# A change to a kernel

A Trainium2 kernel in raw Bass. Each change is traced through the code before it is run; then its result is given, and at the end why.

## The inputs

From the reference program:

~~~python
kernel_name = 'mk_flamingo_gated_d2_seqx_r8_b63ef2'
~~~

The reference program's inputs, by name, type and shape:

~~~text
x: float32 [8, 256, 256]
ctx_2048: float32 [8, 64, 256]
g_xattn: float32 [2]
g_ffn: float32 [2]
L0_xattn_Wq: float32 [256, 256]
L0_xattn_Wg: float32 [256, 256]
L0_xattn_bg: float32 [256]
L0_xattn_Wkv: float32 [512, 256]
L0_xattn_Wo: float32 [256, 256]
L0_ffn_router_w: float32 [8, 256]
L0_ffn_w_gate: float32 [8, 256, 176]
L0_ffn_w_up: float32 [8, 256, 176]
L0_ffn_w_down: float32 [8, 176, 256]
L0_ffn_sw_gate: float32 [256, 704]
L0_ffn_sw_up: float32 [256, 704]
L0_ffn_sw_down: float32 [704, 256]
L0_ffn_shared_gate_w: float32 [256]
L1_xattn_Wq: float32 [256, 256]
L1_xattn_bq: float32 [256]
L1_xattn_Wkv: float32 [256, 512]
L1_xattn_bkv: float32 [512]
L1_xattn_Wp: float32 [256, 256]
L1_xattn_bp: float32 [256]
L1_ffn_router_w: float32 [16, 256]
L1_ffn_gate_w: float32 [16, 176, 256]
L1_ffn_up_w: float32 [16, 176, 256]
L1_ffn_down_w: float32 [16, 256, 176]
L1_ffn_shared_gate_w: float32 [704, 256]
L1_ffn_shared_up_w: float32 [704, 256]
L1_ffn_shared_down_w: float32 [256, 704]
L1_ffn_se_gate_w: float32 [1, 256]
~~~

## The kernel

This version passes the check below. Parts that the changes do not touch are left out, as marked.

~~~python
from contextlib import ExitStack
import concourse.bass as bass
from concourse import mybir
F32 = mybir.dt.float32
F16 = mybir.dt.float16
I32 = mybir.dt.int32
U32 = mybir.dt.uint32
ACT = mybir.ActivationFunctionType
ALU = mybir.AluOpType
AX = mybir.AxisListType.X
P = 128
D = 256
# ... lines 13 to 22 left out
        self.sem, self.start = sem, start
def gated_flamingo(nc, a, out):
    T = a["x"].shape[0]
    NT = T // P
# ... lines 27 to 40 left out
    TOPK = (2, 4)
    NG = tuple(((T * TOPK[l] + E[l] * (P - 1)) // P + 1) // 2 for l in range(2))
# ... lines 43 to 45 left out
    with ExitStack() as ctx:
# ... lines 47 to 80 left out
        xnf = sb("xnf", [P, NT, D])
        kT = xnf[:, 0:8, :].rearrange("p t d -> p (t d)").bitcast(F16).rearrange("p (g k) -> p g k", k=CTX)
# ... lines 83 to 143 left out
        def at_least(eng, s, base, n):
            if isinstance(base, int) and base + n <= 0:
                return
            assert isinstance(base, int) or n > 0, "a wait on a register's value has to be positive"
            if isinstance(s, Count):
                s, n = s.sem, n + s.start
            if isinstance(base, int):
                if base + n > 0:
                    eng.wait_ge(s, base + n)
            else:
                eng.wait_ge(s, base + n)
        def meet(eng, n):
            eng.drain().then_inc(phase, 1)
            eng.wait_ge(phase, 3 * n)
        brow32 = xnf[0:1, 0:3, :]
        w0f, w1f, ctxf = reg32[:, 0:2560], reg32[:, 2560:4608], reg32[:, 4608:5632]
        w1v = w1f.rearrange("p (c n) -> p c n", c=C)
        rwf = [reg32[:, 5632:5632 + C * 9], reg32[:, 5664:5664 + C * 17]]
        def inside(base, s, lo, hi):
            return not isinstance(base, int) or lo <= base + s < hi
        def bc(ap, n):
            return ap.unsqueeze(len(ap.shape)).broadcast_to(list(ap.shape) + [n])
        kv_ps = sem("kv_ps"); kv_parts = sem("kv_parts"); kv_k = sem("kv_k"); kv_kh = sem("kv_kh")
        kv_kl = sem("kv_kl"); sum_ps = sem("sum_ps"); sum_f = sem("sum_f"); sum_hi = sem("sum_hi")
        nm_ready = sem("nm_ready")
        a_xn = sem("a_xn"); a_xT = sem("a_xT"); a_xh = sem("a_xh"); a_xl = sem("a_xl"); a_qg = sem("a_qg")
        a_act = sem("a_act"); a_phi = sem("a_phi"); a_phih = sem("a_phih"); a_phil = sem("a_phil")
        a_nd = sem("a_nd"); a_og = sem("a_og"); a_ogT = sem("a_ogT"); a_ogh = sem("a_ogh")
        a_ogl = sem("a_ogl"); a_out = sem("a_out"); a_x = sem("a_x")
        la_e, la_r, la_phi, la_att, la_og = (low32[:, i] for i in range(5))
        la_t = (low32[:, 5], low32[:, 6])
        la_z = sm[:, 0:2, :]
        la_x = [(wkh[:, 2 * u], wkh[:, 2 * u + 1]) for u in range(2)]
        la_ph, la_pl, la_oh, la_ol = (wkh[:, 4 + i] for i in range(4))
        def stats(*tiles):
            nc.vector.drain()
            for n, t in enumerate(tiles):
                nc.vector.bn_stats(bst[:, n, :], x_sb[:, t, :])
            nc.vector.drain()
            for n, t in enumerate(tiles):
                nc.vector.bn_aggr(mv[:, t, :], bst[:, n, :])
        def stats_end(n):
            nc.vector.drain()
            nc.vector.tensor_scalar(ve[:, :], mv[:, :, 1], LN_EPS, None, ALU.add).then_inc(stats_ready, 1)
        def mm3(out_, lhs, rhs, more=False, begun=False):
            for c in range(C):
                for n, (i, j) in enumerate(HL):
                    last = nc.tensor.matmul(out_, lhs(i, c), rhs(j, c), start=(c == 0 and n == 0 and not begun),
                                            stop=(c == C - 1 and n == 2 and not more))
            return last
        def bias_row(out_, row):
            for h in range(2):
                last = nc.tensor.matmul(out_, ones_h[0:1, :], row[0:1, h, :], start=False, stop=(h == 1))
            return last
        KSH = SFULL + 1
        BLK = T // 512
        def both(name, *first):
            s = sem(name)
            return Count(s, 0), Count(s, first[0])
        r_xn = both("r_xn", NT // 2)
        r_xT = both("r_xT", NT // 2)
        r_xh = both("r_xh", NT // 2)
        r_xl = both("r_xl", NT // 2)
        r_lg = both("r_lg", NT // 2)
        r_lgc = both("r_lgc", NT // 2)
        r_xd = both("r_xd", NT // 2)
        r_nm = both("r_nm", 1)
        r_shift = both("r_shift", 1)
        r_exp = both("r_exp", 1)
        r_sel = both("r_sel", 1)
        r_count = both("r_count", 1)
        r_slots = both("r_slots", 1)
        s_gu = both("s_gu", BLK * KSH)
        s_silu = both("s_silu", BLK * KSH)
        s_h = both("s_h", BLK * KSH)
        s_hh = both("s_hh", BLK * KSH)
        s_hl = both("s_hl", BLK * KSH)
        s_d = both("s_d", BLK * KSH)
        s_accr = both("s_accr", BLK)
        e_xT = both("e_xT", NG[0])
        e_xh = both("e_xh", NG[0])
        e_xl = both("e_xl", NG[0])
        e_gu = both("e_gu", NG[0])
        e_silu = both("e_silu", NG[0])
        e_h = both("e_h", NG[0])
        e_hT = both("e_hT", NG[0])
        e_hh = both("e_hh", NG[0])
        e_hl = both("e_hl", NG[0])
        e_d = both("e_d", NG[0])
        e_y = both("e_y", NG[0])
        e_ld = list(zip(*(both(f"e_ld{u}", 16 * (NG[0] // 2)) for u in range(2))))
        e_st = list(zip(*(both(f"e_st{u}", 16 * (NG[0] // 2)) for u in range(2))))
        RING = (5, 2)
        c_ld = list(zip(*(both(f"c_ld{r}", 16 * TOPK[0] * len(range(r, NT, RING[0]))) for r in range(RING[0]))))
        c_used = both("c_used", NT)
        scattered = both("scattered", 16 * NT * TOPK[0])
        def route_pe(pe, l):
            n = E[l] + 1
            for j in range(NT // 2 + 1):
                if j < NT // 2:
                    at_least(pe, r_xn[l], 0, j + 1)
                    at_least(pe, r_xd[l], 0, j + 1)
                    at_least(pe, r_xl[l], 0, j - 1)
                    for c in range(C):
                        for i in range(2):
                            last = nc.tensor.transpose(PS[:, j % 2, c * TB + i * P:c * TB + (i + 1) * P],
                                                       xnf[:, 2 * j + i, c * P:(c + 1) * P], idf[:, :])
                    last.then_inc(r_xT[l].sem, 1)
                if j >= 1:
                    at_least(pe, r_xl[l], 0, j)
                    at_least(pe, r_lgc[l], 0, j - 2)
                    for i in range(2):
                        t = 2 * (j - 1) + i
                        last = mm3(PS[:, 2 + (j - 1) % 2, i * n:(i + 1) * n], lambda i, c: xnT[:, i, c, t * P:(t + 1) * P],
                                   lambda j, c: rw[l][:, j, c, :])
                    last.then_inc(r_lg[l].sem, 1)
            at_least(pe, r_sel[l], 0, 1)
            cnt = PS[:, 0, 0:(NT + 1) * E[l]]
            nc.tensor.matmul(cnt, tri[:, :], selm[:, :, 0:E[l]], start=True, stop=False, skip_group_check=True)
            for t in range(NT):
                last = nc.tensor.matmul(PS[:, 0, (t + 1) * E[l]:(NT + 1) * E[l]], ones_h[:, :],
                                        selm[:, t:t + 1, 0:E[l]].broadcast_to([P, NT - t, E[l]]),
                                        start=False, stop=(t == NT - 1), skip_group_check=True)
            last.then_inc(r_count[l].sem, 1)
            meet(pe, 3 + 4 * l)
        def route_act(act, l):
            act.wait_ge(rstd_ready, 2 + 2 * l)
            at_least(act, r_nm[l], 0, 1)
            for j in range(NT // 2 + 1):
                if j < NT // 2:
                    t = 2 * j
                    nc.scalar.activation(xnf[:, t, :], x_sb[:, t, :], ACT.Identity, bias=nmr[:, t:t + 1],
                                         scale=rstd[:, t:t + 1]).then_inc(r_xn[l].sem, 1)
                if j >= 1:
                    at_least(act, r_xT[l], 0, j)
                    nc.scalar.activation(xnT[:, 0, :, (j - 1) * TB:j * TB],
                                         PS[:, (j - 1) % 2, :].rearrange("p (c n) -> p c n", c=C), ACT.Copy).then_inc(r_xh[l].sem, 1)
            at_least(act, r_shift[l], 0, 1)
            nc.scalar.activation(ex[:, :, 0:E[l]], ex[:, :, 0:E[l]], ACT.Exp)
            nc.scalar.activation(sm[:, 1, :], lg[:, :, E[l]], ACT.Exp, scale=-1.0).then_inc(r_exp[l].sem, 1)
            meet(act, 3 + 4 * l)
        def route_dve(dve, l):
            n, k_ = E[l], TOPK[l]
            dve.wait_ge(rstd_ready, 2 + 2 * l)
            nc.vector.scalar_tensor_tensor(nmr[:, :], mv[:, :, 0], -1.0, rstd[:, :], ALU.mult, ALU.mult)\
                .then_inc(r_nm[l].sem, 1)
            def normalise(t):
                nc.vector.tensor_scalar(xnf[:, t, :], x_sb[:, t, :], mv[:, t, 0:1], rstd[:, t:t + 1],
                                        ALU.subtract, ALU.mult).then_inc(r_xd[l].sem, 1)
            normalise(1)
            for j in range(NT // 2 + 1):
                if j + 1 < NT // 2:
                    normalise(2 * j + 3)
                if j < NT // 2:
                    at_least(dve, r_xh[l], 0, j + 1)
                    nc.vector.tensor_tensor(xnT[:, 1, :, j * TB:(j + 1) * TB], PS[:, j % 2, :].rearrange("p (c n) -> p c n", c=C),
                                            xnT[:, 0, :, j * TB:(j + 1) * TB], ALU.subtract).then_inc(r_xl[l].sem, 1)
                if j >= 1:
                    at_least(dve, r_lg[l], 0, j)
                    nc.vector.tensor_scalar(lg[:, 2 * j - 2:2 * j, 0:n + 1],
                                            PS[:, 2 + (j - 1) % 2, 0:2 * (n + 1)].rearrange("p (i e) -> p i e", i=2),
                                            1 / SW, None, ALU.mult).then_inc(r_lgc[l].sem, 1)
            dve.drain()
            L = lg[:, :, 0:n]
            flat = wk1[:, :, :].rearrange("p a b -> p (a b)")
            M = NT * n
            hot = flat[:, 0:k_ * M].rearrange("p (k t e) -> p k t e", k=k_, e=n)
            left = flat[:, 1024:1024 + M].rearrange("p (t e) -> p t e", e=n)
            tied = flat[:, 1536:1536 + M].rearrange("p (t e) -> p t e", e=n)
            prod = flat[:, 1024:1024 + k_ * M].rearrange("p (k t e) -> p k t e", k=k_, e=n)
            for k in range(k_):
                src = L if k == 0 else left
                nc.vector.tensor_reduce(sm[:, 0, :], src, AX, ALU.max)
                dve.drain()
                if k == 0:
                    nc.vector.tensor_tensor(ex[:, :, 0:n], L, bc(sm[:, 0, :], n), ALU.subtract).then_inc(r_shift[l].sem, 1)
                nc.vector.tensor_tensor(tied, src, bc(sm[:, 0, :], n), ALU.is_equal)
                dve.drain()
                nc.vector.tensor_tensor(tied, tied, order[:, 0:n].unsqueeze(1).broadcast_to([P, NT, n]), ALU.mult)
                dve.drain()
                nc.vector.tensor_reduce(sm[:, 8, :], tied, AX, ALU.max)
                dve.drain()
                nc.vector.tensor_tensor(hot[:, k], tied, bc(sm[:, 8, :], n), ALU.is_equal)
                dve.drain()
                nc.vector.scalar_tensor_tensor(left, hot[:, k], -3e38, src, ALU.mult, ALU.add)
                dve.drain()
            nc.vector.tensor_scalar(selm[:, 0:NT, 0:n], left, -1.5e38, None, ALU.is_lt).then_inc(r_sel[l].sem, 1)
            at_least(dve, r_exp[l], 0, 1)
            dve.drain()
            for k in range(k_):
                nc.vector.tensor_tensor(prod[:, k], hot[:, k], ex[:, :, 0:n], ALU.mult)
            dve.drain()
            nc.vector.tensor_reduce(wsel[:, 0:k_, :], prod, AX, ALU.add)
            dve.drain()
            if l == 0:
                nc.vector.tensor_tensor(sm[:, 2, :], wsel[:, 0, :], wsel[:, 1, :], ALU.add)
            else:
                nc.vector.tensor_reduce(sm[:, 2, :], ex[:, :, 0:n], AX, ALU.add)
            nc.vector.tensor_scalar(sm[:, 1, :], sm[:, 1, :], 1.0, None, ALU.add)
            dve.drain()
            nc.vector.reciprocal(sm[:, 2, :], sm[:, 2, :])
            nc.vector.reciprocal(sm[:, 1, :], sm[:, 1, :])
            dve.drain()
            for k in range(k_):
                nc.vector.scalar_tensor_tensor(wsel[:, k, :], wsel[:, k, :], tgw[:, 2 + l:3 + l], sm[:, 2, :],
                                               ALU.mult, ALU.mult)
            nc.vector.tensor_scalar(sgate[:, :], sm[:, 1, :], tgw[:, 2 + l:3 + l], None, ALU.mult)
            at_least(dve, r_count[l], 0, 1)
            nc.vector.tensor_scalar(sm[:, 3, 0:n], PS[:, 0, NT * n:(NT + 1) * n], 1 / P,
                                    (P - 1) / P - 0.5 + 0.5 / P, ALU.mult, ALU.add)
            dve.drain()
            nc.vector.tensor_scalar(sm[:, 3, 0:n], sm[:, 3, 0:n], MAGIC, -MAGIC, ALU.add, ALU.add)
            dve.drain()
            pre = flat[:, 1024:1024 + n * n].rearrange("p (e f) -> p e f", e=n)
            nc.vector.tensor_tensor(pre, sm[:, 3:4, 0:n].broadcast_to([P, n, n]), lower[:, 0:n, 0:n], ALU.mult)
            dve.drain()
            nc.vector.tensor_reduce(sm[:, 4, 0:n], pre, AX, ALU.add)
            dve.drain()
            nc.vector.tensor_tensor(sm[:, 5, 0:n], sm[:, 4, 0:n], sm[:, 3, 0:n], ALU.add)
            nc.vector.tensor_scalar(sm[:, 6, 0:n], sm[:, 4, 0:n], float(P), None, ALU.mult)
            dve.drain()
            nc.vector.tensor_tensor(slotv[:, :, 0:n], PS[:, 0, 0:NT * n].rearrange("p (t e) -> p t e", e=n),
                                    sm[:, 6:7, 0:n].broadcast_to([P, NT, n]), ALU.add)
            dve.drain()
            for k in range(k_):
                nc.vector.tensor_tensor(prod[:, k], hot[:, k], slotv[:, :, 0:n], ALU.mult)
            dve.drain()
            nc.vector.tensor_reduce(slotk[:, 0:k_, :], prod, AX, ALU.add)
            dve.drain()
            nc.vector.tensor_copy(slotu[:, 0:k_, :], slotk[:, 0:k_, :])
            w = flat[0:1, 0:NS[l] * n].rearrange("p (j e) -> p j e", e=n)
            nc.vector.tensor_tensor(w, bc(tileno[:, 0:NS[l]], n), sm[0:1, 5:6, 0:n].broadcast_to([1, NS[l], n]), ALU.is_ge)
            dve.drain()
            nc.vector.tensor_reduce(texpf[:, 0:NS[l]], w, AX, ALU.add)
            dve.drain()
            nc.vector.tensor_scalar(texp[:, 0:NS[l]], texpf[:, 0:NS[l]], float(n - 1), None, ALU.min)
            dve.drain().then_inc(r_slots[l].sem, 1)
            meet(dve, 3 + 4 * l)
        def group_rows(ap, base, s):
            v = ap.rearrange("(g n p) d -> g p n d", p=P, n=2)
            return v[base + s] if isinstance(base, int) else \
                v[bass.ds(base + s, 1), :, :, :].rearrange("o p n d -> (o p) n d")
        def ffn_dma(sp, l):
            at_least(sp, scattered[l], 0, 16 * NT * TOPK[l])
            def group(base, s):
                u = s % 2
                if inside(base, s, 0, NG[l]):
                    at_least(sp, e_xT[l], base, s - 1)
                    sp.dma_start(xg[:, 2 * u:2 * u + 2, :], group_rows(xs[l], base, s)).then_inc(e_ld[l][u].sem, 16)
                if inside(base, s, 4, NG[l] + 4):
                    at_least(sp, e_y[l], base, s - 3)
                    sp.dma_start(group_rows(ys[l], base, s - 4), xg[:, 4 + 2 * u:6 + 2 * u, :])\
                        .then_inc(e_st[l][u].sem, 16)
            steps(sp, NG[l] + 4, 2, 4, 4, group)
        def ffn_pool(pl, l):
# ... lines 399 to 404 stand in the diff
            if l == 0:
                for n in range(3):
                    load_item(pl, n)
                split_items(pl, 0, GU_EARLY)
            for u in range(2):
                at_least(pl, e_st[l][u], 0, 16 * (NG[l] // 2))
            for t in range(NT):
                r = t % RING[l]
                at_least(pl, c_used[l], 0, t + 1 - RING[l])
                for k in range(TOPK[l]):
                    nc.gpsimd.indirect_dma_start(xg[:, r * TOPK[l] + k, :], None, ys[l][:, :],
                                                 bass.IndirectOffsetOnAxis(ap=slotu[:, k, t:t + 1], axis=0))\
                        .then_inc(c_ld[l][r].sem, 16)
        HALF = BLK // 2 * KSH
        def halves(half, fn):
            for s in range(half * HALF, (half + 1) * HALF + 1):
                fn(s, s < (half + 1) * HALF, s > half * HALF)
        def ffn_pe(pe, l):
            def shared_step(s, front, back):
                u, k, b = s % 2, s % KSH, s // KSH
                if front:
                    at_least(pe, s_h[l], 0, s - 1)
                    for h in range(2 if k < SFULL else 1):
                        last = mm3(PS[:, 2 * u + h, :], lambda i, c: sgu[:, i, c, (2 * k + h) * P:(2 * k + h + 1) * P],
                                   lambda j, c: xnT[:, j, c, b * 512:(b + 1) * 512])
                    last.then_inc(s_gu[l].sem, 1)
                if back:
                    kd, v = (s - 1) % KSH, (s - 1) % 2
                    r = P if kd < SFULL else SREM
                    at_least(pe, s_hh[l], 0, s)
                    at_least(pe, s_hl[l], 0, s)
                    if kd == 0:
                        at_least(pe, s_accr[l], 0, (s - 1) // KSH)
                    for i in range(4):
                        for n, (h, j) in enumerate(HL):
                            last = nc.tensor.matmul(PS[:, 4 + i, 0:D], wkh[0:r, 2 * h + v, i * P:(i + 1) * P],
                                                    sdn[0:r, j, kd, :], start=(kd == 0 and n == 0),
                                                    stop=(kd == KSH - 1 and n == 2))
                    last.then_inc(s_d[l].sem, 1)
            pe.wait_ge(shared_ready[l], 1)
            halves(0, shared_step)
            pe.wait_ge(experts_ready[l], 1)
            at_least(pe, r_slots[l], 0, 1)
            at_least(pe, s_accr[l], 0, BLK // 2)
            def transposes(base, s):
                at_least(pe, e_ld[l][s % 2], base * 8, 16 * (s // 2 + 1))
                for n in range(2):
                    for c in range(C):
                        last = nc.tensor.transpose(PS[:, 4 + s % 2, (2 * n + c) * P:(2 * n + c + 1) * P],
                                                   xg[:, 2 * (s % 2) + n, c * P:(c + 1) * P], idf[:, :])
                last.then_inc(e_xT[l].sem, 1)
            def experts(base, s):
                j = slice(2 * (base + s), 2 * (base + s) + 2) if isinstance(base, int) else bass.ds(base * 2 + 2 * s, 2)
                return nc.values_load_multi_w_load_instructions(
                    texp[0:1, j], [mybir.EngineType.PE], min_val=0, max_val=E[l] - 1,
                    skip_runtime_bounds_check_because="the table's entries are clamped to E - 1 where it is written")[1]
            def group(base, s):
                u = s % 2
                if inside(base, s, 0, NG[l] - 1):
                    transposes(base, s + 1)
                if inside(base, s, 0, NG[l]):
                    e = experts(base, s)
                    at_least(pe, e_xl[l], base, s + 1)
                    for n in range(2):
                        last = mm3(PS[:, 2 * u + n, 0:EG], lambda i, c: wkh[:, 2 * u + i, (2 * n + c) * P:(2 * n + c + 1) * P],
                                   lambda h, c: GU[l][:, bass.ds(e[n], 1), h, c, :].rearrange("p o n -> p (o n)"))
                    last.then_inc(e_gu[l].sem, 1)
                at_least(pe, e_hl[l], base, s - 1)
                if inside(base, s, 1, NG[l] + 1):
                    at_least(pe, e_h[l], base, s)
                    for n in range(2):
                        for c in range(C):
                            last = nc.tensor.transpose(PS[0:EC, 6, (2 * n + c) * P:(2 * n + c + 1) * P],
                                                       wk1[:, 3 - u, n * EI + c * EC:n * EI + (c + 1) * EC], idf[:, :])
                    last.then_inc(e_hT[l].sem, 1)
                if inside(base, s, 2, NG[l] + 2):
                    e = experts(base, s - 2)
                    at_least(pe, e_y[l], base, s - 2)
                    for n in range(2):
                        last = mm3(PS[:, 7, n * D:(n + 1) * D],
                                   lambda i, c: wkh[0:EC, 4 + 2 * u + i, (2 * n + c) * P:(2 * n + c + 1) * P],
                                   lambda h, c: DN[l][:, bass.ds(e[n], 1), h, c, :].rearrange("p o n -> p (o n)"))
                    last.then_inc(e_d[l].sem, 1)
# ... lines 488 to 525 left out
        def ffn_dve(dve, l):
# ... lines 527 to 534 left out
            def combine(t):
                r = t % RING[l]
                at_least(dve, c_ld[l][r], 0, 16 * TOPK[l] * (t // RING[l] + 1))
                for k in range(TOPK[l]):
                    dve.drain()
                    last = nc.vector.scalar_tensor_tensor(x_sb[:, t, :], xg[:, r * TOPK[l] + k, :], wsel[:, k, t:t + 1],
# ... lines 541 to 627 left out
        q_iT = [xnf[:, 12 + 2 * u:14 + 2 * u, :].rearrange("p t d -> p (t d)").bitcast(F16)
                .rearrange("p (g n) -> p g n", n=P) for u in range(2)]
        h_e = [wk1[:, 0:2], wk1[:, 2:4], xnf[:, 8:12, :].rearrange("p t d -> p (t d)").rearrange("p (h k) -> p h k", h=2),
# ... lines 631 to 659 left out
        def values_dve(dve):
            dve.wait_ge(p_v, 1)
            vf = [xnf[:, 8 + 2 * m:10 + 2 * m, :].rearrange("p r d -> p (r d)") for m in range(C)]
# ... lines 663 to 1006 left out
        def _(sp):
            sp.dma_start(ctxf.rearrange("p (c n) -> p c n", c=C),
                         a["ctxT"].rearrange("(c p) n -> p c n", c=C)).then_inc(ld_ctx, 16)
            sp.dma_start(w0f.rearrange("p (c n) -> p c n", c=C),
                         a["wa0"].rearrange("(c p) n -> p c n", c=C)).then_inc(ld_w0, 16)
            sp.dma_start(x_sb[:, :, :], a["x"].rearrange("(t p) d -> p t d", p=P)).then_inc(ld_x, 16)
            sp.dma_start(g4[:, 0:2], a["g_xattn"].rearrange("(o n) -> o n", o=1).broadcast_to([P, 2])).then_inc(ld_small, 16)
            sp.dma_start(g4[:, 2:4], a["g_ffn"].rearrange("(o n) -> o n", o=1).broadcast_to([P, 2])).then_inc(ld_small, 16)
            for n, name in enumerate(("bq", "bk", "bp")):
                sp.dma_start(brow32[:, n, :], a[name].rearrange("(o n) -> o n", o=1)).then_inc(ld_small, 16)
            sp.dma_start(bv[:, :], a["bvT"]).then_inc(ld_small, 16)
            sp.dma_start(bg[:, :], a["bg"].rearrange("(o n) -> o n", o=1)).then_inc(ld_small, 16)
            sp.dma_start(w1f.rearrange("p (c n) -> p c n", c=C),
                         a["wa1"].rearrange("(c p) n -> p c n", c=C)).then_inc(ld_w1, 16)
            for l in range(2):
                sp.dma_start(rwf[l].rearrange("p (c n) -> p c n", c=C),
                             a[f"rw{l}"].rearrange("(c p) n -> p c n", c=C)).then_inc(ld_rw, 16)
            sp.wait_ge(const_ready, 1)
            for l in range(2):
                v = xs[l].rearrange("(p r) d -> p r d", p=P)
                sp.dma_start(v, zero[:, :].unsqueeze(1).broadcast_to([P, NS[l], D])).then_inc(zeroed[l], 16)
            def load(slot, rounds, src, cols, rows=P):
                at_least(sp, stg_split[slot], *rounds)
                sp.dma_start(stg[0:rows, slot, 0:cols].rearrange("p (c n) -> p c n", n=src.shape[-1]), src)\
# ... lines 1031 to 1046 left out
            steps(sp, E[0] // 2, 1, 0, 0, two_experts)
            ffn_dma(sp, 0)
            for n in range(EARLY_LOADS, len(items)):
                load_item(sp, n)
            ffn_dma(sp, 1)
            for t in range(NT):
                at_least(sp, c_used[1], 0, t + 1)
                sp.dma_start(out.rearrange("(t p) d -> t p d", p=P)[t], x_sb[:, t, :]).then_inc(out_done, 16)
            sp.wait_ge(out_done, 16 * NT)
        def split_on_pool(pl, slot, seen, cols, hi, lo, rows=P):
# ... lines 1057 to 1166 left out
        def _(act):
# ... lines 1168 to 1196 left out
            def normalise(base, s):
                at_least(act, a_xT, base, s - 1)
                for i in range(2):
# ... lines 1200 to 1205 left out
                    last = nc.scalar.activation(xnf[:, 2 * (s % 2) + i, :], xt, ACT.Identity, bias=m, scale=r)
# ... lines 1207 to 1341 left out
        def _(pe):
# ... lines 1343 to 1373 left out
            def tokens(base, s):
                at_least(pe, a_xn, base, s + 1)
                at_least(pe, a_xl, base, s)
                for i in range(2):
                    for c in range(C):
                        last = nc.tensor.transpose(PS[:, 0, c * TB + i * P:c * TB + (i + 1) * P],
                                                   xnf[:, 2 * (s % 2) + i, c * P:(c + 1) * P], idf[:, :])
# ... lines 1381 to 1479 left out
~~~

## The check

Each version is built for the chip and then run in the instruction-level simulator with its race detector on. The run must end, and the outputs must be finite and agree with the reference within bounds. A version can fail by a data race, a semaphore race, a deadlock, NaN or inf, wrong values, a read of memory that it has not written, or a refusal by the build. The simulator fills memory that was never written with NaN and refuses most reads of bytes that still belong to an earlier tile. The race detector takes semaphore waits and drains, with what follows from them, as order. Queue order serves between TensorE's matmuls and transposes, except in the row-tile case below; on another engine it does not order a compute instruction's write after an earlier compute instruction's read, whatever the distance. It also counts as data races, when nothing orders them, two engines on one PSUM bank and 32-partition quadrant, reads included; two matmuls from different row tiles of one tiling mode into one bank and quadrant; and two Pool instructions in which different Q7 cores both read or both write the same 16 partitions, the cores being counted from each operand's start partition. A wait on an engine's compute instruction covers its earlier compute instructions. Most reads of SBUF or PSUM bytes last written under another tensor's name are refused, padding included.

## Change 1, to the kernel above

~~~diff
--- before.py
+++ after.py
@@ -399,6 +399,7 @@
             at_least(pl, r_slots[l], 0, 1)
             pl.wait_ge(zeroed[l], 16)
             for t in range(NT):
+                at_least(pl, scattered[l], 0, 16 * (t - 1) * TOPK[l])
                 for k in range(TOPK[l]):
                     nc.gpsimd.indirect_dma_start(xs[l][:, :], bass.IndirectOffsetOnAxis(ap=slotu[:, k, t:t + 1], axis=0),
                                                  xnf[:, t, :], None).then_inc(scattered[l].sem, 16)
~~~

### Trace

1. The diff has one hunk, in `ffn_pool`. It adds `at_least(pl, scattered[l], 0, 16 * (t - 1) * TOPK[l])` at the top of the `for t in range(NT)` scatter loop. It touches one semaphore (`scattered`) and the Pool queue. No buffer, PSUM bank, shape or index changes.

2. Argument values. `scattered = both("scattered", 16 * NT * TOPK[0])` gives two Counts on one semaphore: start 0 for l = 0, start `16 * NT * TOPK[0]` for l = 1. In `at_least`, base is the int 0, so `if isinstance(base, int) and base + n <= 0: return` runs before the Count's start is added.
   - t = 0: n is negative, so no wait is emitted for either l.
   - t = 1: n = 0, so no wait either.
   - t = 2: n = 32 for l = 0 and 64 for l = 1, so real waits begin here.
   The slices of `xnf` reach tile 15 and the kernel seems to have 16 tiles. The argument needs only that NT is at least 3, which `xnf[:, 0:8, :]` already shows.

3. Can the added wait block for ever? At t the queue has already issued t * TOPK DMAs, each with `.then_inc(scattered[l].sem, 16)`. The wait asks for (t - 1) * TOPK of them.
   - t = 2, l = 0: 4 DMAs issued, 64 increments coming, 32 asked.
   - t = 8: 16 issued, 256 coming, 224 asked.
   - t = NT - 1: (NT - 1) * 2 issued, (NT - 2) * 2 asked.
   For l = 1 the start adds l = 0's total, which SP has awaited in full with `at_least(sp, scattered[l], 0, 16 * NT * TOPK[l])`. The count can always be reached, so the deadlock question closes on the increments already issued ahead of each wait.

4. Who can meet the first wait? Trace l = 0, names d(t,k). Pool issues d(0,0), d(0,1), d(1,0), d(1,1) with no wait on `scattered` between them, because t = 0 and t = 1 emit none. All four increment the same semaphore by 16. Then `wait_ge(scattered, 32)` stands in front of d(2,0). Is 32 reached only by d(0,0) and d(0,1)?
   - The Trainium skill's DMA page says two DMAs through the same engine are not ordered in completion, and that for SWDGE all 16 engines post a +1 each.
   - So 32 can come from d(1,0) and d(1,1), or from parts of all four.
   - The page gives this very case: two DMAs in flight on one semaphore let a wait for the earlier pass on the later one's early increments, and it asks for one semaphore per in-flight slot.
   The wait is therefore met by different increments. This is a finding.

5. Does anything else order the four? The lines before the loop, `at_least(pl, r_slots[l], 0, 1)` and `pl.wait_ge(zeroed[l], 16)`, order only what precedes the scatters. Between d(0,*) and d(1,*) there is only Pool issue order, which is not completion order.

6. Middle trip, t = 8, l = 0: 16 DMAs issued, wait at 224 of 256. Two of the sixteen may be outstanding, and they need not be d(7,*). The earlier waits (192 of 224 at t = 7) were ambiguous too, so nothing narrows it. For l = 1, t = 2: start + 64 with 8 DMAs outstanding gives start + 128 possible, the same ambiguity.

7. How do the other waits on DMA counts avoid this? The final `scattered` wait in `ffn_dma` takes the whole total, which only all increments can reach. `e_ld` and `e_st` have one semaphore per u. `c_ld` has one per ring slot, and `combine` waits on `16 * TOPK[l] * (t // RING[l] + 1)`; the gather into that slot is held by `at_least(pl, c_used[l], 0, t + 1 - RING[l])`, so the slot has at most one round in flight. The new wait alone asks for a partial count on a shared semaphore with a further round in flight.

8. Does the data suffer? The wait only delays issue. The scatters read `xnf[:, t, :]` and `slotu`, and write rows of `xs`, all unchanged, and SP still waits for the full total before reading `xs`. No stale read or wrong value follows from the insertion.

9. Weighing. Values, space and progress are untouched. What is left is, in layer 0, a wait at 32 with 64 increments in flight from four unordered DMAs, present on every schedule, and the same ambiguity in layer 1. The race check should name it at t = 2 of the first layer. The remaining doubt is whether it treats one Pool queue's completions as ordered, which the skill denies. The forecast is a semaphore race.

Verdict before the run: it fails with a semaphore race (chance of passing: 8 in 100).

### Result

The version failed with a semaphore race.

~~~text
SemaphoreRace: Pool (I-499) waits for semaphore $201 scattered >= 32, which can be met by Pool (I-487) (incremented it to 16), Pool (I-490) (incremented it to 32) and also by Pool (I-493) (incremented it to 48), Pool (I-496) (incremented it to 64): on hardware the wait may pass after either.
~~~

## Trying a fix

Step 4 found it: I-499 is d(2,0); I-487 and I-490, counted to 32, are tile 0's scatters, while I-493 and I-496 are tile 1's, uncounted and unordered on $201. The wait must count everything issued; doing so at even t keeps the (t - 1) guarantee.

~~~diff
--- before.py
+++ after.py
@@ -400,5 +400,6 @@
             pl.wait_ge(zeroed[l], 16)
             for t in range(NT):
-                at_least(pl, scattered[l], 0, 16 * (t - 1) * TOPK[l])
+                if t % 2 == 0:
+                    at_least(pl, scattered[l], 0, 16 * t * TOPK[l])
                 for k in range(TOPK[l]):
                     nc.gpsimd.indirect_dma_start(xs[l][:, :], bass.IndirectOffsetOnAxis(ap=slotu[:, k, t:t + 1], axis=0),
~~~

At t = 2, l = 0, the wait asks 64 with exactly 64 issued; later scatters are ordered after it. Odd t inherits the wait at t - 1, so tiles up to t - 2 have always landed. For l = 1 the start adds layer 0's whole total. Every count is reachable, no semaphore is added, and SP's final wait is unchanged. A small risk remains in left-out lines. Chance of passing: 95 in 100.

The patched version passed the check.

The patch cures the fault, as the run confirms; it was not run on a chip. It adds more order than the change asked for: at even t tile t - 1 must land too, giving up its overlap with tile t. "The wait must count everything issued" is stricter than the rule: an uncounted scatter is also safe if it was issued behind a wait that already needed all the counted ones, and scatters on another semaphore do not enter. One semaphore per parity of t, as `e_ld` has per u, would keep that overlap. Layer 1's waits were not tested alone.

## Why change 1 failed

Here, where every DMA adds the same 16, an increment that the wait does not count is safe only if it is ordered after the wait or after the increments counted. The Trainium skill's DMA page gives DMAs in flight no such order. Before the change, the printed lines awaited `scattered` only at a layer's full total.

On a chip the wait could also pass early, but nothing printed relies on it: SP still awaits the full total before reading `xs`.

The trace in hindsight. The forecast was right, and step 4 decided it. The recounts of steps 3 and 6 hold: 224 asked of 256 issued at t = 8, 192 of 224 at t = 7, and start + 64 of start + 128 in layer 1 at t = 2. Step 6's "Two of the sixteen may be outstanding" is too narrow: the 32 missing increments can be spread over more than two DMAs, as step 4's "parts of all four" allows. The result settles step 9's doubt: completions on the one Pool queue do not count as ordered. The message names layer 0's first wait only, so no run shows layer 1's ambiguity by itself. Nor was step 8's claim of unharmed values tested on the failing version.

To carry over. When a change adds a wait on a partial count of a semaphore that DMAs in flight raise by the same amount, list every increment that the wait does not count; any that is ordered neither after the wait nor after the increments counted can meet it in their place.
